# A change to a kernel

A Trainium2 kernel in raw Bass. Each change is traced through the code before it is run; then its result is given, and at the end why.

## The inputs

The reference program's inputs, by name, type and shape:

~~~text
x: float32 [16, 56, 256]
ctx_2048: float32 [16, 1500, 256]
L0_attn_w_qkv: float32 [768, 256]
L0_attn_w_out: float32 [256, 256]
L0_attn_w_c1: float32 [64, 256]
L0_attn_w_c2: float32 [1, 64]
L0_xattn_wq: float32 [256, 256]
L0_xattn_bq: float32 [256]
L0_xattn_wkv: float32 [512, 256]
L0_xattn_bkv: float32 [512]
L0_xattn_wp: float32 [256, 256]
L0_xattn_bp: float32 [256]
L0_ffn_gate_w: float32 [256, 8]
L0_ffn_gate_b: float32 [8]
L0_ffn_w1: float32 [8, 256, 1024]
L0_ffn_b1: float32 [8, 1024]
L0_ffn_w2: float32 [8, 1024, 256]
L0_ffn_b2: float32 [8, 256]
~~~

## The kernel

This version passes the check below. Parts that the changes do not touch are left out, as marked.

~~~python
from contextlib import ExitStack
import numpy as np
import concourse.bass as bass
from concourse import mybir
ALU = mybir.AluOpType
ACT = mybir.ActivationFunctionType
AX = mybir.AxisListType
F32 = mybir.dt.float32
F32R = mybir.dt.float32r
BF16 = mybir.dt.bfloat16
U32 = mybir.dt.uint32
I32 = mybir.dt.int32
B, S, D = 16, 56, 256
M = 1500
H, DH = 16, 16
E, F = 8, 1024
P = 128
CH = D // P
SP = 64
TILES = B * SP // P
HG = P // DH
PAIRS = H // 2
# ... lines 23 to 30 left out
EPS = 1e-5
ROUND = 12582912.0
# ... lines 33 to 39 left out
BANK_A = 7
def decoder_layer(nc, x_tok, x_T, ctx_T, w_qkv_T, w_out_T, wq, bq_row, w_kv_T, bk_col, bv_row, wp, bp_row,
                  gate_w, gate_b_row, w1, b1, w2, b2, rope_cos, rope_sin, head_mask, causal, ident, iota_row, sel,
                  before, valid, dump, iota_tiles, out):
    with ExitStack() as ctx:
        def sb(name, shape, dt=F32):
            return ctx.enter_context(nc.sbuf_tensor(name, shape, dt))[:]
        def sem(name):
            return ctx.enter_context(nc.semaphore(name))
        ps = ctx.enter_context(nc.psum_tensor("ps", [P, 8, 512], F32))
# ... lines 50 to 53 left out
        swp_b = sb("swp_b", [P, D])
        wpqT = sb("wpqT", [P, CH, D], BF16)
        bp_b = sb("bp_b", [P, D])
        gw_sb = sb("gw_sb", [P, CH, E])
        gb_b = sb("gb_b", [P, E])
# ... lines 59 to 63 left out
        neg_half = sb("neg_half", [P, TILES])
        x1_all = sb("x1_all", [P, TILES, D])
        o_all = sb("o_all", [P, TILES, D])
        acc = x1_all
        comb = sb("comb", [P, 2, TILES])
        slot_gather = sb("slot_gather", [P, TILES, 2], U32)
        slot_scatter = sb("slot_scatter", [P, TILES, 2], U32)
# ... lines 71 to 76 stand in the diff
            return attention.enter_context(nc.sbuf_tensor(name, shape, dt))[:]
        cos_sb = sb("cos_sb", [P, DH])
# ... lines 79 to 97 left out
        a_t2 = sb("a_t2", [P, 2 * D])
# ... lines 99 to 105 left out
        a_y = sb("a_y", [P, D])
        a_x1 = sb("a_x1", [P, D])
        a_q1 = sb("a_q1", [P, D])
# ... lines 109 to 119 left out
        a_xq = sb("a_xq", [P, D], BF16)
# ... lines 121 to 130 left out
        a_sx = sb("a_sx", [P, 1])
        a_rsx = sb("a_rsx", [P, 1])
# ... lines 133 to 138 stand in the diff
        w_t = [spare[:, 512 * n:512 * n + 512].rearrange("p (c n) -> p c n", c=CH) for n in (2, 3)]
        w_int = [spare[:, 256 * n:256 * n + 256].bitcast(BF16).rearrange("p (c n) -> p c n", c=CH) for n in (8, 9)]
        w_diag = [spare[:, 256 * n:256 * n + 256].rearrange("p (c n) -> p c n", c=CH) for n in (10, 11)]
        before32 = pr[:].rearrange("p a b -> p (a b)")[:, CH * 2 * D:CH * 2 * D + P]
        w_am = sm[:, 0:CH, 0:2]
        w_s = sm[:, CH:2 * CH, 0:2]
        w_rs = sm[:, 2 * CH:3 * CH, 0:2]
        attention.close()
# ... lines 147 to 154 stand in the diff
        e_sum = sb("e_sum", [P, GT])
        oh16 = sb("oh16", [P, TILES, E], BF16)
        idx8 = sb("idx8", [P, TILES, E], U32)
        st8 = sb("st8", [P, TILES, 6])
        mv8 = sb("mv8", [P, TILES, 2])
# ... lines 160 to 167 left out
        got = w1_sb[:, 0:2].rearrange("p e c f -> p (e c f)").rearrange("p (k t n) -> p k t n", k=2, t=TILES)
# ... lines 169 to 193 left out
        o_done = sem("o_done")
# ... lines 195 to 197 left out
        a_rope = sem("a_rope")
        a_v_done = sem("a_v_done")
        a_vb_done = sem("a_vb_done")
        a_tqk_done = sem("a_tqk_done")
        a_qkT_done = sem("a_qkT_done")
# ... lines 203 to 211 left out
        a_pT_done = sem("a_pT_done")
        a_pv_done = sem("a_pv_done")
        a_o_done = sem("a_o_done")
# ... lines 215 to 227 left out
        a_q1_done = sem("a_q1_done")
        a_q_done = sem("a_q_done")
# ... lines 230 to 239 stand in the diff
        xg_in = sem("xg_in")
        b1_in = sem("b1_in")
# ... lines 242 to 249 left out
        hT_act = sem("hT_act")
        hT_dve = sem("hT_dve")
# ... lines 252 to 259 stand in the diff
        ys_tiles = ys.rearrange("(g p) n -> g p n", p=P)
        FOR_KV = [(wkv_raw, w_kv_T), (bk_sb[:], bk_col), (bv_b[:], bv_row)]
        FOR_DEC = [(wqkv_sb[:], w_qkv_T), (cos_sb[:], rope_cos), (sin_sb[:], rope_sin), (id32[:], ident),
                   (hmask[:], head_mask), (causal_sb[:], causal), (wout_sb[:], w_out_T)]
        SMALL = [(w_nat[0], wq), (w_nat[1], wp), (bq_b[:], bq_row), (bp_b[:], bp_row), (gw_sb[:], gate_w),
                 (gb_b[:], gate_b_row), (sel_sb[:], sel), (before32, before), (valid_sb[:], valid),
                 (dump_sb[:], dump), (iota_t[:], iota_tiles), (iota8[:], iota_row)]
        def unit_slots(slot):
# ... lines 268 to 273 stand in the diff
        @block.vector
        def _(dve):
            V = nc.vector
            def quantise(src, am, s, rs, t1, dst, own, n, rows):
                shape = [P, rows, D]
                V.tensor_reduce(am, src, AX.X, ALU.max, apply_absolute_value=True).then_inc(own, 1)
                dve.wait_ge(own, n + 1)
                V.tensor_scalar(s, am, 1.0 / 127.0, 1e-8, ALU.mult, ALU.max).then_inc(own, 1)
                dve.wait_ge(own, n + 2)
                V.reciprocal(rs, s).then_inc(own, 1)
                dve.wait_ge(own, n + 3)
                V.tensor_tensor(t1, src, rs.unsqueeze(2).to_broadcast(shape), ALU.mult).then_inc(own, 1)
                dve.wait_ge(own, n + 4)
                V.tensor_scalar(t1, t1, ROUND, ROUND - 127.0, ALU.add, ALU.max).then_inc(own, 1)
                dve.wait_ge(own, n + 5)
                V.tensor_scalar(dst, t1, ROUND + 127.0, ROUND, ALU.min, ALU.subtract).then_inc(own, 1)
            V.memset(a_pace[:], 0.0).then_inc(o_done, 1)
# ... lines 291 to 293 left out
            V.tensor_tensor(wkv_lo[:], wkv_raw, wkv_hi[:].bitcast(F32), ALU.subtract).then_inc(set_dve, 1)
            def weights_to_int8(n):
                quantise(w_nat[n], w_am[:, :, n], w_s[:, :, n], w_rs[:, :, n], w_t[n], w_int[n], set_dve, 2 + 8 * n, CH)
                for c in range(CH):
                    V.tensor_scalar(w_diag[n][:, c], id32[:], w_s[:, c, n:n + 1], None, ALU.mult).then_inc(set_dve, 1)
# ... lines 299 to 334 left out
            def a_step(k, t):
# ... lines 336 to 372 left out
                elif k == 9:
# ... lines 374 to 379 left out
                    V.bn_aggr(a_mv[:], a_st[:]).then_inc(a_ln, 1)
                    dve.wait_ge(a_ln, 3 * t + 2)
                    V.tensor_scalar(a_ve[:], a_mv[:, 1:2], EPS, None, ALU.add).then_inc(a_ln, 1)
# ... lines 383 to 385 left out
                    V.tensor_scalar(a_x1, a_y, a_mv[:, 0:1], a_rstd[:], ALU.subtract, ALU.mult).then_inc(a_x1_done, 1)
                elif k == 10:
                    dve.wait_ge(a_x1_done, t + 1)
                    V.tensor_reduce(a_am[:], a_x1, AX.X, ALU.max, apply_absolute_value=True).then_inc(a_quant, 1)
                    dve.wait_ge(a_quant, 5 * t + 1)
                    V.tensor_scalar(a_sx[:], a_am[:], 1.0 / 127.0, 1e-8, ALU.mult, ALU.max).then_inc(a_quant, 1)
                    dve.wait_ge(a_quant, 5 * t + 2)
                    V.reciprocal(a_rsx[:], a_sx[:]).then_inc(a_quant, 1)
                    dve.wait_ge(a_quant, 5 * t + 3)
                    V.tensor_scalar(a_q1, a_x1, a_rsx[:], ROUND, ALU.mult, ALU.add).then_inc(a_quant, 1)
                    dve.wait_ge(a_quant, 5 * t + 4)
                    V.tensor_scalar(a_q1, a_q1, ROUND - 127.0, ROUND + 127.0, ALU.max, ALU.min).then_inc(a_quant, 1)
                    dve.wait_ge(a_quant, 5 * t + 5)
                    V.tensor_scalar(a_xq[:], a_q1, ROUND, None, ALU.subtract).then_inc(a_xq_done, 1)
                elif k == 12:
                    dve.wait_ge(a_qp_done, t + 1)
                    V.scalar_tensor_tensor(a_q1, ps[:, BANK_A, 0:D], a_sx[:], swq_b[:], ALU.mult, ALU.mult).then_inc(a_q1_done, 1)
                    dve.wait_ge(a_q1_done, t + 1)
                    V.tensor_tensor(a_q1, a_q1, bq_b[:], ALU.add).then_inc(a_q_done, 1)
                elif k == 13:
                    dve.wait_ge(a_qhi_done, t + 1)
                    V.tensor_tensor(qT_lo[:], ps[:, BANK_A, 0:D].rearrange("p (c n) -> p c n", c=CH),
                                    qT_hi[:].bitcast(F32), ALU.subtract).then_inc(a_qlo_done, 1)
            def kbd_part(j):
                dve.wait_ge(a_qkT_done, 1)
# ... lines 411 to 416 stand in the diff
                    if u % 4 == 3:
                        c = u // 4
                        if c == 0:
# ... lines 420 to 426 stand in the diff
                    if slot < PAIRS:
                        max_step(b, slot)
# ... lines 429 to 437 stand in the diff
            dve.wait_ge(ctx_hi_done, 1)
            V.tensor_tensor(ctx_lo[:, 0], ctx_raw[:, 0], ctx_hi[:, 0].bitcast(F32), ALU.subtract).then_inc(ctx_lo_done, 1)
            ctx_hi_step(0, 0, 1, True)
            dve.wait_ge(dec_in, 16 * len(FOR_DEC))
            for k in range(A_STEPS):
# ... lines 443 to 452 left out
                elif k == 7:
# ... lines 454 to 456 left out
            dve.wait_ge(a_qlo_done, 1)
            for g in range(CH):
# ... lines 459 to 502 stand in the diff
            for t in range(TILES):
                own(V.max_index(idx8[:, t], top[:, t], lg[:, t]))
            own(V.tensor_tensor(sm[:, 7], top[:, :, 1], top[:, :, 0], ALU.subtract))
            at["gaps"] = n[0]
            settle()
            own(V.tensor_copy(sm8[:, 2], idx8[:]))
            settle()
            for i, dst in enumerate((sel1, sel2)):
                own(V.tensor_tensor(dst, iota8[:].unsqueeze(1).to_broadcast([P, TILES, E]),
                                    sm8[:, 2, :, i:i + 1].to_broadcast([P, TILES, E]), ALU.is_equal))
            settle()
            for dst in (sel1, sel2):
                own(V.tensor_scalar(dst, dst, valid_sb[:], None, ALU.mult))
# ... lines 516 to 528 stand in the diff
            own(V.tensor_copy(tots, tot))
            own(V.memset(cum[:, 0], 0.0))
            settle()
            for t in range(1, TILES):
                own(V.tensor_tensor(cum[:, t], cum[:, t - 1], tots[:, t - 1], ALU.add))
# ... lines 534 to 569 left out
            def bias_step(g, first=False):
                for i in range(2):
# ... lines 572 to 576 left out
                    V.tensor_tensor(hb[:, 512 * i:512 * i + 512], ps[:, H_BANK + i], b1_row[:, 512 * i:512 * i + 512],
                                    ALU.add).then_inc(hb_done, 1)
            def around(g, left=GT, first=False):
# ... lines 580 to 589 left out
                V.tensor_tensor(y_sb[:], ps[:, Y_BANK, 0:D], b2_row[:], ALU.add).then_inc(y_ready, 1)
            bias_step(0, True)
            around(0, first=True)
            with dve.Fori(1, GT - 3) as g:
# ... lines 594 to 610 stand in the diff
                sp.dma_start(dst, src[:]).then_inc(kv_in, 16)
            def load_x(t, first=False):
                if not first:
                    sp.wait_ge(a_y_done, t)
                sp.dma_start(a_x[:], x_tok[bass.ds(t, 1)].rearrange("a p n -> (a p) n")).then_inc(x_in, 16)
                sp.dma_start(a_xT[:], x_T[bass.ds(t, 1)].rearrange("a p c n -> (a p) c n")).then_inc(x_in, 16)
            def load_ctx(b, j, c, first=False):
                if not first:
                    sp.wait_ge(ctx_lo_done, CHUNKS * b + c - 1)
                sp.dma_start(ctx_raw[:, (CHUNKS * j + c) % 2], ctx_T[bass.ds(b, 1), c].rearrange("a p c n -> (a p) c n")).then_inc(ctx_in[(CHUNKS * j + c) % 2], 16)
            load_ctx(0, 0, 0, True)
            load_x(0, True)
            for dst, src in FOR_DEC:
                sp.dma_start(dst, src[:]).then_inc(dec_in, 16)
            load_ctx(0, 0, 1, True)
            for dst, src in SMALL:
                sp.dma_start(dst, src[:]).then_inc(small_in, 16)
# ... lines 628 to 630 left out
            sp.wait_ge(set_pool, 5)
            sp.dma_start(xs_tiles.rearrange("g p n -> p g n"), zeros[:].unsqueeze(1).to_broadcast([P, GT, D])).then_inc(zeroed, 16)
            load_ctx(1, 1, 2)
            with sp.Fori(0, TILES - 1) as it:
                load_x(it + 1)
                for j in range(2):
                    for c in range(CHUNKS):
                        load_ctx(2 * it + 2 + j, j, c)
            sp.wait_ge(o_done, 1 + 2 * B)
            for e in range(E):
                sp.dma_start(w1_sb[:, e], w1[e]).then_inc(w_in, 16)
                sp.dma_start(w2_sb[:, e], w2[e]).then_inc(w_in, 16)
            def load_xg(g):
                sp.dma_start(xg[:], xs_tiles[bass.ds(g, 1)].rearrange("a p n -> (a p) n")).then_inc(xg_in, 16)
            def load_b1(g):
                e = sp.value_load(e_tab[0:1, bass.ds(g, 1)], min_val=0, max_val=E - 1)
                sp.dma_start(b1_row[:], b1[bass.ds(e, 1)].to_broadcast([P, F])).then_inc(b1_in, 16)
            def load_b2(g):
                e = sp.value_load(e_tab[0:1, bass.ds(g, 1)], min_val=0, max_val=E - 1)
                sp.dma_start(b2_row[:], b2[bass.ds(e, 1)].to_broadcast([P, D])).then_inc(b2_in, 16)
            sp.wait_ge(p_dve, at["tiles known"])
            load_b1(0)
            load_b2(0)
            sp.wait_ge(scattered, 16 * 2 * TILES)
            load_xg(0)
            sp.wait_ge(tx_done, 1)
            load_xg(1)
            sp.wait_ge(hb_done, 2)
            load_b1(1)
            sp.wait_ge(tx_done, 2)
            load_xg(2)
            def around(g, left=GT):
                if left > 2:
                    sp.wait_ge(hb_done, 2 * g + 4)
                    load_b1(g + 2)
                if left > 3:
                    sp.wait_ge(tx_done, g + 3)
                    load_xg(g + 3)
                sp.wait_ge(y_ready, g + 1)
                sp.dma_start(ys_tiles[bass.ds(g, 1)].rearrange("a p n -> (a p) n"), y_sb[:]).then_inc(y_out, 16)
                if left > 1:
                    load_b2(g + 1)
            with sp.Fori(0, GT - 3) as g:
                around(g)
# ... lines 675 to 681 stand in the diff
        @block.gpsimd
        def _(pool):
            nc.gpsimd.memset(ones[:], 1.0).then_inc(set_pool, 1)
            nc.gpsimd.memset(neg_half[:], -0.5).then_inc(set_pool, 1)
# ... lines 686 to 688 left out
            def ctx_lo_step(b, j, c, first=False):
# ... lines 690 to 693 left out
                nc.gpsimd.tensor_tensor(ctx_lo[:, k], ctx_raw[:, k], ctx_hi[:, k].bitcast(F32),
                                        ALU.subtract).then_inc(ctx_lo_done, 1)
            def kbd_step(t, batches=(0, 1)):
                pool.wait_ge(a_qkT_done, t + 1)
                for j in batches:
                    for g in range(CH):
                        nc.gpsimd.tensor_tensor(
                            a_kbd[:, j, g],
                            a_qkT[:, CH + g, SP * j:SP * j + SP].unsqueeze(1).to_broadcast([P, HG, SP]),
                            hmask[:].unsqueeze(2).to_broadcast([P, HG, SP]), ALU.mult).then_inc(a_kbd_done, 1)
# ... lines 704 to 709 stand in the diff
                if not first:
                    pool.wait_ge(s_done, PAIRS * (2 * t + j - 1))
                for src, dst in parts:
                    for g in range(CH):
                        nc.gpsimd.tensor_tensor(
                            dst[:, j, g],
                            src[:, g, SP * j:SP * j + SP].bitcast(F32).unsqueeze(1).to_broadcast([P, HG, SP]),
                            hmask[:].unsqueeze(2).to_broadcast([P, HG, SP]), ALU.mult).then_inc(qbd_done, 1)
# ... lines 718 to 725 left out
            rstd_step(0)
# ... lines 727 to 736 stand in the diff
                ctx_lo_step(2 * it + 2, 0, 2)
# ... lines 738 to 747 stand in the diff
                for k in range(2):
                    nc.gpsimd.indirect_dma_start(
# ... lines 750 to 766 stand in the diff
                return nc.scalar.copy(dst, src)
            def weights_step(n):
                act.wait_ge(set_pe, 2 * n + 1)
                copy((wqqT, wpqT)[n][:], ps[:, BANK_S + n].bitcast(BF16)[:, 0:CH * D].rearrange("p (c n) -> p c n", c=CH)).then_inc(set_act, 1)
                act.wait_ge(set_pe, 2 * n + 2)
                copy((swq_b, swp_b)[n][:], ps[:, BANK_T + n, 0:D]).then_inc(set_act, 1)
# ... lines 773 to 786 left out
            def pT_step(b, p, q):
                n = (3 * p + q) % 2
                act.wait_ge(tr_done, 3 * PAIRS * b + 3 * p + q + 1)
                copy(pT[0:MT, n], ps[0:MT, BANK_T + n].rearrange("p (t n) -> p t n", t=TPC)).then_inc(pT_outer, 1)
            def oT_step(b, half):
                act.wait_ge(pv_done, PAIRS * b + 4 * half + 4)
                copy(oT_sb[:, 4 * half:4 * half + 4], ps[:, BANK_O].rearrange("p (c n) -> p c n", c=4)).then_inc(oT_done, 1)
            def a_step(k, t):
                if k == 1:
                    act.wait_ge(a_v_done, t + 1)
                    for j in range(2):
                        for hp in range(2):
                            src = ps[SP * j:SP * j + SP, BANK_A, 0:D].rearrange("p (r h d) -> p r h d", r=PAIRS, h=2)
                            copy(a_vb[SP * hp:SP * hp + SP, :, j, DH * hp:DH * hp + DH], src[:, :, hp]).then_inc(a_vb_done, 1)
                elif k == 2:
                    act.wait_ge(a_tqk_done, t + 1)
                    copy(a_qkT, ps[:, BANK_A].rearrange("p (c n) -> p c n", c=4)).then_inc(a_qkT_done, 1)
# ... lines 804 to 806 left out
                elif k in (5, 6):
                    act.wait_ge(a_tp_done, 2 * t + k - 4)
                    copy(a_pT[:, 4 * (k - 5):4 * (k - 5) + 4], ps[:, BANK_A].rearrange("p (c n) -> p c n", c=4)).then_inc(a_pT_done, 1)
                elif k == 8:
                    act.wait_ge(a_to_done, t + 1)
                    copy(a_oT, ps[:, BANK_A, 0:D].rearrange("p (c n) -> p c n", c=CH)).then_inc(a_oT_done, 1)
                elif k == 9:
                    act.wait_ge(a_x1_done, t + 1)
                    copy(x1_all[:, bass.ds(t, 1)].rearrange("p a n -> p (a n)"), a_x1).then_inc(a_x1_kept, 1)
                elif k == 11:
                    act.wait_ge(a_txq_done, t + 1)
                    copy(a_xqT[:], ps[:, BANK_A].bitcast(BF16)[:, 0:D].rearrange("p (c n) -> p c n", c=CH)).then_inc(a_xqT_done, 1)
# ... lines 819 to 830 stand in the diff
                    if slot < PAIRS:
                        exp_step(b, j, slot)
                    elif units_on:
                        exp_step(b + 1, 1 - j, 0)
                    if not hurry:
                        units(b + 1, 1 - j, early)
                    pT_step(b, slot - 1, 2)
                    if t_next is not None:
                        a_step(A_AT.get(PAIRS * j + slot, -1), t_next)
                    units(b + 1, 1 - j, late)
                oT_step(b, 1)
            act.wait_ge(kv_in, 16 * len(FOR_KV))
            for k in range(A_STEPS):
                if k < UNITS:
                    units(0, 0, [k])
                a_step(k, 0)
# ... lines 847 to 863 stand in the diff
                act.wait_ge(tx_done, g + 1)
                copy(xgT[:], ps[:, XG_BANK, 0:D].rearrange("p (c n) -> p c n", c=CH)).then_inc(xgT_done, 1)
# ... lines 866 to 868 left out
            def around(g, left=GT):
                act.wait_ge(th_done, 2 * g + 1)
                copy(hT[:, 0:4], ps[:, TH_BANK].rearrange("p (f n) -> p f n", f=4)).then_inc(hT_act, 1)
# ... lines 872 to 883 left out
        def _(pe):
            mm = nc.tensor.matmul
            def transpose(dst, src, n):
                return nc.tensor.transpose(dst, src, (id16 if src.dtype == BF16 else id32)[0:n, 0:n])
# ... lines 888 to 960 left out
            def a_step(k, t, first=False):
                A = ps[:, BANK_A]
# ... lines 963 to 989 left out
                elif k in (5, 6):
                    pe.wait_ge(a_exp_done, t + 1)
                    if k == 6:
                        pe.wait_ge(a_pT_done, 2 * t + 1)
# ... lines 994 to 997 left out
                elif k == 7:
                    pe.wait_ge(a_pT_done, 2 * t + 2)
# ... lines 1000 to 1002 left out
                elif k == 8:
                    pe.wait_ge(a_o_done, 2 * t + 2)
# ... lines 1005 to 1017 left out
                elif k == 12:
                    pe.wait_ge(a_xqT_done, t + 1)
                    for c in range(CH):
                        last = mm(A[:, 0:D], a_xqT[:, c], wqqT[:, c], start=(c == 0), stop=(c == CH - 1))
                    last.then_inc(a_qp_done, 1)
                elif k == 13:
                    pe.wait_ge(a_q_done, t + 1)
# ... lines 1025 to 1031 stand in the diff
                    elif units_on:
                        scores(b + 1, 1 - j, 0)
                    early, late = unit_slots(slot) if units_on else ([], [])
                    if slot > 1:
# ... lines 1036 to 1047 stand in the diff
                    for u in late:
                        unit(b + 1, 1 - j, u)
                o_back(b)
            pe.wait_ge(set_dve, 2)
            pe.wait_ge(set_pool, 5)
            for k in range(A_STEPS):
# ... lines 1054 to 1057 left out
                a_step(k, 0, True)
                if k in (4, 6):
# ... lines 1060 to 1095 stand in the diff
            mm(ps[:, 6, 0:TILES * E], ones16[:], choices, start=True, stop=True).then_inc(p_pe, 1)
            def expert_of(g):
                return pe.value_load(e_tab[0:1, bass.ds(g, 1)], min_val=0, max_val=E - 1)
# ... lines 1099 to 1201 left out
~~~

## The check

Each version is built for the chip and then run in the instruction-level simulator with its race detector on. The run must end, and the outputs must be finite and agree with the reference within bounds. A version can fail by a data race, a semaphore race, a deadlock, NaN or inf, wrong values, a read of memory that it has not written, or a refusal by the build. The simulator fills memory that was never written with NaN and refuses most reads of bytes that still belong to an earlier tile. The race detector takes semaphore waits and drains, with what follows from them, as order. Queue order serves between TensorE's matmuls and transposes, except in the row-tile case below; on another engine it does not order a compute instruction's write after an earlier compute instruction's read, whatever the distance. It also counts as data races, when nothing orders them, two engines on one PSUM bank and 32-partition quadrant, reads included; two matmuls from different row tiles of one tiling mode into one bank and quadrant; and two Pool instructions in which different Q7 cores both read or both write the same 16 partitions, the cores being counted from each operand's start partition. A wait on an engine's compute instruction covers its earlier compute instructions. Most reads of SBUF or PSUM bytes last written under another tensor's name are refused, padding included.

## Change 1, to the kernel above

~~~diff
--- before.py
+++ after.py
@@ -71,6 +71,7 @@
         e_tab = sb("e_tab", [P, GT], I32)
         sm = sb("sm", [P, 16, TILES])
         zeros = sb("zeros", [P, D])
+        lg_all = sb("lg_all", [P, TILES, E])
         whole = sb
         attention = ExitStack()
         def sb(name, shape, dt=F32):
@@ -133,6 +134,17 @@
         negmax = sb("negmax", [P, 2])
         sumexp = sb("sumexp", [P, 2, PAIRS])
         rsum = sb("rsum", [P, 2, PAIRS])
+        b_am = sb("b_am", [P, 1])
+        b_s = sb("b_s", [P, 1])
+        b_rs = sb("b_rs", [P, 1])
+        b_st = sb("b_st", [P, 6])
+        b_mv = sb("b_mv", [P, 2])
+        b_ve = sb("b_ve", [P, 1])
+        b_rstd = sb("b_rstd", [P, 1])
+        b_pace = sb("b_pace", [P, 1])
+        b_q, b_oq, b_y, b_x2 = a_q1, a_xq, a_y, a_x1
+        b_x2T = a_t2[:, 0:D].rearrange("p (c n) -> p c n", c=CH)
+        b_oqT = a_t2[:, D:D + P].bitcast(BF16).rearrange("p (c n) -> p c n", c=CH)
         wkv_raw = pr[:].rearrange("p a b -> p (a b)")[:, 0:CH * 2 * D].rearrange("p (c n) -> p c n", c=CH)
         spare = v_sb[:, 1].rearrange("p b c -> p (b c)")
         w_nat = [spare[:, 512 * n:512 * n + 512].rearrange("p (c n) -> p c n", c=CH) for n in (0, 1)]
@@ -147,8 +159,6 @@
         sb = whole
         w1_sb = sb("w1_sb", [P, E, CH, F])
         w2_sb = sb("w2_sb", [P, E, FT, D])
-        f_oq = sb("f_oq", [P, TILES, D], BF16)
-        f_oqT = sb("f_oqT", [P, TILES, CH, P], BF16)
         x2T = sb("x2T", [P, CH, TILES, P])
         sm8 = sb("sm8", [P, 16, TILES, E])
         e_cmp = sb("e_cmp", [P, GT, E])
@@ -230,10 +240,23 @@
         a_tq_done = sem("a_tq_done")
         a_qhi_done = sem("a_qhi_done")
         a_qlo_done = sem("a_qlo_done")
+        b_grid = sem("b_grid")
+        b_oq_done = sem("b_oq_done")
+        b_toq_done = sem("b_toq_done")
+        b_oqT_done = sem("b_oqT_done")
+        b_p_done = sem("b_p_done")
+        b_sum = sem("b_sum")
+        b_ln = sem("b_ln")
+        b_rstd_done = sem("b_rstd_done")
+        b_x2_done = sem("b_x2_done")
+        b_x2_kept = sem("b_x2_kept")
+        b_tx2_done = sem("b_tx2_done")
+        b_x2T_done = sem("b_x2T_done")
+        b_gate_done = sem("b_gate_done")
+        b_lg_done = sem("b_lg_done")
         p_dve = sem("p_dve")
         p_pe = sem("p_pe")
         p_act = sem("p_act")
-        p_pool = sem("p_pool")
         w_in = sem("w_in")
         zeroed = sem("zeroed")
         scattered = sem("scattered")
@@ -252,8 +275,11 @@
         m2_done = sem("m2_done")
         y_ready = sem("y_ready")
         gathered = [sem(f"gathered{t}") for t in range(TILES)]
-        f_dve = sem("f_dve")
-        f_pool = sem("f_pool")
+        f_sum = sem("f_sum")
+        f_stat = sem("f_stat")
+        f_var = sem("f_var")
+        f_rstd = sem("f_rstd")
+        f_out = sem("f_out")
         xs = nc.dram_tensor("xs", (DUMP + 2 * TILES * P, D), F32).ap()
         ys = nc.dram_tensor("ys", (GT * P, D), F32).ap()
         xs_tiles = xs[0:DUMP].rearrange("(g p) n -> g p n", p=P)
@@ -268,6 +294,7 @@
             edges = [0, 2, 3, 5, 6, 8, 10, 11, UNITS]
             us = list(range(edges[slot - 1], edges[slot]))
             return (us[:1], us[1:]) if slot < PAIRS else ([], us)
+        B_SLOTS = {1: 0, 3: 1, 4: 2, 7: 3, 8: 4, 9: 5}
         A_AT = {s: s - 1 for s in range(1, 1 + A_STEPS)}
         block = ctx.enter_context(nc.Block())
         at = {}
@@ -411,6 +438,45 @@
                 for g in range(CH):
                     V.tensor_tensor(a_kbd[:, j, g], a_qkT[:, CH + g, SP * j:SP * j + SP].unsqueeze(1).to_broadcast([P, HG, SP]),
                                     hmask[:].unsqueeze(2).to_broadcast([P, HG, SP]), ALU.mult).then_inc(a_kbd_done, 1)
+            def b_step(k, t):
+                if k == 2:
+                    dve.wait_ge(b_p_done, t + 1)
+                    V.scalar_tensor_tensor(b_y, ps[:, BANK_A, 0:D], b_s[:], swp_b[:], ALU.mult, ALU.mult).then_inc(b_sum, 1)
+                elif k == 5:
+                    dve.wait_ge(b_gate_done, t + 1)
+                    V.tensor_tensor(lg_all[:, bass.ds(t, 1)].rearrange("p a e -> p (a e)"), ps[:, BANK_A, 0:E], gb_b[:],
+                                    ALU.add).then_inc(b_lg_done, 1)
+                    dve.wait_ge(b_x2_kept, t + 1)
+            def b_tail(k, t):
+                if k == 0:
+                    dve.wait_ge(o_done, 1 + 4 * (t + 1))
+                    o = o_all[:, bass.ds(t, 1)].rearrange("p a n -> p (a n)")
+                    V.tensor_reduce(b_am[:], o, AX.X, ALU.max, apply_absolute_value=True).then_inc(b_grid, 1)
+                    dve.wait_ge(b_grid, 5 * t + 1)
+                    V.tensor_scalar(b_s[:], b_am[:], 1.0 / 127.0, 1e-8, ALU.mult, ALU.max).then_inc(b_grid, 1)
+                    dve.wait_ge(b_grid, 5 * t + 2)
+                    V.reciprocal(b_rs[:], b_s[:]).then_inc(b_grid, 1)
+                    dve.wait_ge(b_grid, 5 * t + 3)
+                    V.tensor_scalar(b_q, o, b_rs[:], ROUND, ALU.mult, ALU.add).then_inc(b_grid, 1)
+                    dve.wait_ge(b_grid, 5 * t + 4)
+                    V.tensor_scalar(b_q, b_q, ROUND - 127.0, ROUND + 127.0, ALU.max, ALU.min).then_inc(b_grid, 1)
+                    dve.wait_ge(b_grid, 5 * t + 5)
+                    V.tensor_scalar(b_oq[:], b_q, ROUND, None, ALU.subtract).then_inc(b_oq_done, 1)
+                elif k == 2:
+                    dve.wait_ge(b_sum, 3 * t + 1)
+                    V.tensor_tensor(b_y, b_y, bp_b[:], ALU.add).then_inc(b_sum, 1)
+                    dve.wait_ge(b_sum, 3 * t + 2)
+                    V.tensor_tensor(b_y, b_y, x1_all[:, bass.ds(t, 1)].rearrange("p a n -> p (a n)"), ALU.add).then_inc(b_sum, 1)
+                    dve.wait_ge(b_sum, 3 * t + 3)
+                    V.bn_stats(b_st[:], b_y).then_inc(b_ln, 1)
+                    dve.wait_ge(b_ln, 3 * t + 1)
+                    V.memset(b_pace[:], 0.0)
+                    V.bn_aggr(b_mv[:], b_st[:]).then_inc(b_ln, 1)
+                    dve.wait_ge(b_ln, 3 * t + 2)
+                    V.tensor_scalar(b_ve[:], b_mv[:, 1:2], EPS, None, ALU.add).then_inc(b_ln, 1)
+                elif k == 3:
+                    dve.wait_ge(b_rstd_done, t + 1)
+                    V.tensor_scalar(b_x2, b_y, b_mv[:, 0:1], b_rstd[:], ALU.subtract, ALU.mult).then_inc(b_x2_done, 1)
             def unit_steps(b, j, us, ctx_on):
                 for u in us:
                     unit_step(b, j, u)
@@ -420,7 +486,7 @@
                             ctx_hi_step(b, j, 2)
                         elif ctx_on:
                             ctx_hi_step(b + 1, 1 - j, c - 1)
-            def batch(b, j, t, t_next, units_on):
+            def batch(b, j, t, t_next, units_on, t_before):
                 ctx_on = t_next is not None
                 for slot in range(1, PAIRS + 1):
                     early, late = unit_slots(slot) if units_on else ([], [])
@@ -429,9 +495,14 @@
                     elif units_on:
                         max_step(b + 1, 0)
                     pT_step(b, slot - 1)
+                    bk = B_SLOTS.get(PAIRS * j + slot, -1)
+                    if t_before is not None:
+                        b_step(bk, t_before)
                     unit_steps(b + 1, 1 - j, early, ctx_on)
                     if t_next is not None:
                         a_step(A_AT.get(PAIRS * j + slot, -1), t_next)
+                    if t_before is not None:
+                        b_tail(bk, t_before)
                     unit_steps(b + 1, 1 - j, late, ctx_on)
                 o_step(b, j, t)
             ctx_hi_step(0, 0, 0, True)
@@ -459,44 +530,24 @@
                 V.tensor_tensor(qbd_lo[:, 0, g], qT_lo[:, g, 0:SP].bitcast(F32).unsqueeze(1).to_broadcast([P, HG, SP]),
                                 hmask[:].unsqueeze(2).to_broadcast([P, HG, SP]), ALU.mult).then_inc(qbd_done, 1)
             max_step(0, 0)
-            with dve.Fori(0, TILES - 1) as it:
-                batch(2 * it, 0, it, it + 1, True)
-                batch(2 * it + 1, 1, it, it + 1, True)
-            batch(B - 2, 0, TILES - 1, None, True)
-            batch(B - 1, 1, TILES - 1, None, False)
+            batch(0, 0, 0, 1, True, None)
+            batch(1, 1, 0, 1, True, None)
+            with dve.Fori(1, TILES - 1) as it:
+                batch(2 * it, 0, it, it + 1, True, it - 1)
+                batch(2 * it + 1, 1, it, it + 1, True, it - 1)
+            batch(B - 2, 0, TILES - 1, None, True, TILES - 2)
+            batch(B - 1, 1, TILES - 1, None, False, TILES - 2)
+            for k in range(6):
+                b_step(k, TILES - 1)
+                b_tail(k, TILES - 1)
             n = [0]
             def own(ins):
                 ins.then_inc(p_dve, 1)
                 n[0] += 1
-            def settle(k=None):
-                dve.wait_ge(p_dve, n[0] if k is None else k)
-            dve.wait_ge(o_done, 1 + 2 * B)
-            quantise(o_all[:], sm[:, 0], sm[:, 1], sm[:, 9], o_all[:], f_oq[:], p_dve, 0, TILES)
-            n[0] = at["integers"] = 6
-            for t in range(TILES):
-                dve.wait_ge(p_pe, TILES + t + 1)
-                own(V.scalar_tensor_tensor(o_all[:, t], ps[:, 4 + t % 4, 0:D], sm[:, 1, t:t + 1], swp_b[:], ALU.mult, ALU.mult))
-            settle()
-            own(V.tensor_tensor(o_all[:], o_all[:], bp_b[:].unsqueeze(1).to_broadcast([P, TILES, D]), ALU.add))
-            settle()
-            own(V.tensor_tensor(o_all[:], o_all[:], x1_all[:], ALU.add))
-            settle()
-            for t in range(TILES):
-                own(V.bn_stats(st8[:, t], o_all[:, t]))
-            settle()
-            for t in range(TILES):
-                own(V.bn_aggr(mv8[:, t], st8[:, t]))
-            settle()
-            own(V.tensor_scalar(sm[:, 2], mv8[:, :, 1], EPS, None, ALU.add))
-            at["variances"] = n[0]
-            dve.wait_ge(p_pool, 1)
-            for t in range(TILES):
-                own(V.tensor_scalar(acc[:, t], o_all[:, t], mv8[:, t, 0:1], sm[:, 3, t:t + 1], ALU.subtract, ALU.mult))
-            dve.wait_ge(p_pe, 4 * TILES)
-            lg, top, sel1, sel2, slots = sm8[:, 0], sm8[:, 1], sm8[:, 3], sm8[:, 4], sm8[:, 5]
-            own(V.tensor_tensor(lg, ps[:, 4, 0:TILES * E].rearrange("p (t e) -> p t e", e=E),
-                                gb_b[:].unsqueeze(1).to_broadcast([P, TILES, E]), ALU.add))
-            settle()
+            def settle():
+                dve.wait_ge(p_dve, n[0])
+            dve.wait_ge(b_lg_done, TILES)
+            lg, top, sel1, sel2, slots = lg_all, sm8[:, 1], sm8[:, 3], sm8[:, 4], sm8[:, 5]
             for t in range(TILES):
                 own(V.max(top[:, t], lg[:, t]))
             settle()
@@ -516,13 +567,13 @@
             settle()
             own(V.tensor_tensor(oh16[:], sel1, sel2, ALU.add))
             at["choices"] = n[0]
-            dve.wait_ge(p_act, 2 * TILES + 1)
+            dve.wait_ge(p_act, 1)
             own(V.tensor_scalar(sm[:, 10], sm[:, 8], 1.0, None, ALU.add))
             settle()
             own(V.reciprocal(comb[:, 0], sm[:, 10]))
             settle()
             own(V.tensor_tensor(comb[:, 1], sm[:, 8], comb[:, 0], ALU.mult))
-            dve.wait_ge(p_pe, 4 * TILES + 2)
+            dve.wait_ge(p_pe, 2)
             tot = ps[:, 6, 0:TILES * E].rearrange("p (t e) -> p t e", e=E)
             rank = ps[:, 5, 0:TILES * E].rearrange("p (t e) -> p t e", e=E)
             tots, cum = sm8[:, 6], sm8[:, 7]
@@ -594,17 +645,24 @@
                 around(g)
             for left in (3, 2, 1):
                 around(GT - left, left)
+            def normalise(t):
+                dve.wait_ge(f_rstd, t + 1)
+                V.tensor_scalar(o_all[:, t], acc[:, t], mv8[:, t, 0:1], sm[:, 5, t:t + 1],
+                                ALU.subtract, ALU.mult).then_inc(f_out, 1)
             for t in range(TILES):
                 dve.wait_ge(gathered[t], 32)
                 for k in range(2):
-                    V.scalar_tensor_tensor(acc[:, t], got[:, k, t], comb[:, k, t:t + 1], acc[:, t], ALU.mult, ALU.add).then_inc(f_dve, 1)
-                    dve.wait_ge(f_dve, 3 * t + k + 1)
-                V.bn_stats(st8[:, t], acc[:, t]).then_inc(f_dve, 1)
-            dve.wait_ge(f_dve, 3 * TILES)
-            for t in range(TILES):
-                V.bn_aggr(mv8[:, t], st8[:, t]).then_inc(f_dve, 1)
-            dve.wait_ge(f_dve, 4 * TILES)
-            V.tensor_scalar(sm[:, 4], mv8[:, :, 1], EPS, None, ALU.add).then_inc(f_dve, 1)
+                    V.scalar_tensor_tensor(acc[:, t], got[:, k, t], comb[:, k, t:t + 1], acc[:, t], ALU.mult, ALU.add).then_inc(f_sum, 1)
+                    dve.wait_ge(f_sum, 2 * t + k + 1)
+                V.bn_stats(st8[:, t], acc[:, t]).then_inc(f_stat, 1)
+                dve.wait_ge(f_stat, 2 * t + 1)
+                V.bn_aggr(mv8[:, t], st8[:, t]).then_inc(f_stat, 1)
+                dve.wait_ge(f_stat, 2 * t + 2)
+                V.tensor_scalar(sm[:, 4, t:t + 1], mv8[:, t, 1:2], EPS, None, ALU.add).then_inc(f_var, 1)
+                if t >= 3:
+                    normalise(t - 3)
+            for t in range(TILES - 3, TILES):
+                normalise(t)
         @block.sync
         def _(sp):
             for dst, src in FOR_KV:
@@ -675,7 +733,7 @@
             for left in (3, 2, 1):
                 around(GT - left, left)
             for t in range(TILES):
-                sp.wait_ge(f_pool, 1 + 1 + t)
+                sp.wait_ge(f_out, t + 1)
                 for j in range(2):
                     sp.dma_start(out[2 * t + j], o_all[SP * j:SP * j + S, t]).then_inc(out_done, 16)
             sp.wait_ge(out_done, 16 * B)
@@ -704,6 +762,9 @@
             def rstd_step(t):
                 pool.wait_ge(a_ln, 3 * t + 3)
                 nc.gpsimd.tensor_tensor(a_rstd[:], a_ve[:], neg_half[:, 0:1], ALU.pow).then_inc(a_rstd_done, 1)
+            def b_rstd_step(t):
+                pool.wait_ge(b_ln, 3 * t + 3)
+                nc.gpsimd.tensor_tensor(b_rstd[:], b_ve[:], neg_half[:, 0:1], ALU.pow).then_inc(b_rstd_done, 1)
             def qbd_step(t, j, first=False, parts=((qT_hi, qbd_hi), (qT_lo, qbd_lo))):
                 if j == 0:
                     pool.wait_ge(a_qlo_done, t + 1)
@@ -727,10 +788,12 @@
             qbd_step(0, 0, True, ((qT_hi, qbd_hi),))
             pool.wait_ge(qbd_done, 4)
             qbd_step(0, 1, True)
-            with pool.Fori(0, TILES - 1) as it:
+            def iteration(it, t_before):
                 ctx_lo_step(2 * it + 1, 1, 1)
                 kbd_step(it + 1)
                 ctx_lo_step(2 * it + 1, 1, 2)
+                if t_before is not None:
+                    b_rstd_step(t_before)
                 ctx_lo_step(2 * it + 2, 0, 0)
                 ctx_lo_step(2 * it + 2, 0, 1)
                 rstd_step(it + 1)
@@ -738,10 +801,13 @@
                 qbd_step(it + 1, 0)
                 ctx_lo_step(2 * it + 3, 1, 0)
                 qbd_step(it + 1, 1)
+            iteration(0, None)
+            with pool.Fori(1, TILES - 1) as it:
+                iteration(it, it - 1)
             ctx_lo_step(B - 1, 1, 1)
             ctx_lo_step(B - 1, 1, 2)
-            pool.wait_ge(p_dve, at["variances"])
-            nc.gpsimd.tensor_tensor(sm[:, 3], sm[:, 2], neg_half[:], ALU.pow).then_inc(p_pool, 1)
+            b_rstd_step(TILES - 2)
+            b_rstd_step(TILES - 1)
             pool.wait_ge(zeroed, 16)
             pool.wait_ge(p_dve, at["slots"])
             for t in range(TILES):
@@ -750,17 +816,18 @@
                         out=xs, out_offset=bass.IndirectOffsetOnAxis(ap=slot_scatter[:, t, k:k + 1], axis=0),
                         in_=acc[:, t], in_offset=None).then_inc(scattered, 16)
             pool.wait_ge(y_out, 16 * GT)
+            def last_rstd(t):
+                pool.wait_ge(f_var, t + 1)
+                nc.gpsimd.tensor_tensor(sm[:, 5, t:t + 1], sm[:, 4, t:t + 1], neg_half[:, 0:1], ALU.pow).then_inc(f_rstd, 1)
             for t in range(TILES):
                 for k in range(2):
                     nc.gpsimd.indirect_dma_start(
                         out=got[:, k, t], out_offset=None, in_=ys,
                         in_offset=bass.IndirectOffsetOnAxis(ap=slot_gather[:, t, k:k + 1], axis=0)).then_inc(gathered[t], 16)
-            pool.wait_ge(f_dve, 4 * TILES + 1)
-            nc.gpsimd.tensor_tensor(sm[:, 5], sm[:, 4], neg_half[:], ALU.pow).then_inc(f_pool, 1)
-            pool.wait_ge(f_pool, 1)
-            for t in range(TILES):
-                nc.gpsimd.tensor_scalar(o_all[:, t], acc[:, t], mv8[:, t, 0:1], sm[:, 5, t:t + 1],
-                                        ALU.subtract, ALU.mult).then_inc(f_pool, 1)
+                if t >= 3:
+                    last_rstd(t - 3)
+            for t in range(TILES - 3, TILES):
+                last_rstd(t)
         @block.scalar
         def _(act):
             def copy(dst, src):
@@ -819,12 +886,22 @@
                 elif k == 13:
                     act.wait_ge(a_tq_done, t + 1)
                     copy(qT_hi[:], ps[:, BANK_A, 0:D].rearrange("p (c n) -> p c n", c=CH)).then_inc(a_qhi_done, 1)
-            def batch(b, j, t_next, units_on):
+            def b_step(k, t):
+                if k == 1:
+                    act.wait_ge(b_toq_done, t + 1)
+                    copy(b_oqT, ps[:, BANK_A].bitcast(BF16)[:, 0:D].rearrange("p (c n) -> p c n", c=CH)).then_inc(b_oqT_done, 1)
+                elif k == 4:
+                    act.wait_ge(b_tx2_done, t + 1)
+                    copy(b_x2T, ps[:, BANK_A, 0:D].rearrange("p (c n) -> p c n", c=CH)).then_inc(b_x2T_done, 1)
+                    copy(acc[:, bass.ds(t, 1)].rearrange("p a n -> p (a n)"), b_x2).then_inc(b_x2_kept, 1)
+            def batch(b, j, t_next, units_on, t_before):
                 for slot in range(1, PAIRS + 1):
                     early, late = unit_slots(slot) if units_on else ([], [])
                     if slot == PAIRS // 2 + 1:
                         oT_step(b, 0)
                     pT_step(b, slot - 1, 0)
+                    if t_before is not None:
+                        b_step(B_SLOTS.get(PAIRS * j + slot, -1), t_before)
                     hurry = early and late and late[0] % 4 == 1
                     if hurry:
                         units(b + 1, 1 - j, early)
@@ -847,17 +924,15 @@
                 if k in (4, 6):
                     weights_step(k // 2 - 2)
             exp_step(0, 0, 0)
-            with act.Fori(0, TILES - 1) as it:
-                batch(2 * it, 0, it + 1, True)
-                batch(2 * it + 1, 1, it + 1, True)
-            batch(B - 2, 0, None, True)
-            batch(B - 1, 1, None, False)
-            for t in range(TILES):
-                act.wait_ge(p_pe, t + 1)
-                copy(f_oqT[:, t], ps[:, t % 4].bitcast(BF16)[:, 0:D].rearrange("p (c n) -> p c n", c=CH)).then_inc(p_act, 1)
-            for t in range(TILES):
-                act.wait_ge(p_pe, 2 * TILES + t + 1)
-                copy(x2T[:, :, t], ps[:, t % 4, 0:D].rearrange("p (c n) -> p c n", c=CH)).then_inc(p_act, 1)
+            batch(0, 0, 1, True, None)
+            batch(1, 1, 1, True, None)
+            with act.Fori(1, TILES - 1) as it:
+                batch(2 * it, 0, it + 1, True, it - 1)
+                batch(2 * it + 1, 1, it + 1, True, it - 1)
+            batch(B - 2, 0, None, True, TILES - 2)
+            batch(B - 1, 1, None, False, TILES - 2)
+            for k in range(6):
+                b_step(k, TILES - 1)
             act.wait_ge(p_dve, at["gaps"])
             nc.scalar.activation(sm[:, 8], sm[:, 7], ACT.Exp).then_inc(p_act, 1)
             def xgT_step(g):
@@ -1025,7 +1100,41 @@
                     for c in range(CH):
                         last = transpose(A[:, P * c:P * c + P], a_q1[:, P * c:P * c + P], P)
                     last.then_inc(a_tq_done, 1)
-            def batch(b, j, t_next, units_on):
+            def b_step(k, t, beside=False):
+                A = ps[:, BANK_A]
+                if k == 1:
+                    if beside:
+                        pe.wait_ge(a_rope, t + 3)
+                        pe.wait_ge(a_vb_done, 4 * t + 12)
+                    pe.wait_ge(b_oq_done, t + 1)
+                    for c in range(CH):
+                        last = transpose(A.bitcast(BF16)[:, P * c:P * c + P], b_oq[:, P * c:P * c + P], P)
+                    last.then_inc(b_toq_done, 1)
+                elif k == 2:
+                    if beside:
+                        pe.wait_ge(a_qkT_done, t + 3)
+                    pe.wait_ge(b_oqT_done, t + 1)
+                    for c in range(CH):
+                        last = mm(A[:, 0:D], b_oqT[:, c], wpqT[:, c], start=(c == 0), stop=(c == CH - 1))
+                    last.then_inc(b_p_done, 1)
+                elif k == 4:
+                    if beside:
+                        pe.wait_ge(a_pT_done, 2 * t + 6)
+                    pe.wait_ge(b_x2_done, t + 1)
+                    for c in range(CH):
+                        last = transpose(A[:, P * c:P * c + P], b_x2[:, P * c:P * c + P], P)
+                    last.then_inc(b_tx2_done, 1)
+                elif k == 5:
+                    if beside:
+                        pe.wait_ge(a_o_done, 2 * t + 6)
+                    pe.wait_ge(b_x2T_done, t + 1)
+                    for c in range(CH):
+                        last = mm(A[:, 0:E], b_x2T[:, c], gw_sb[:, c], start=(c == 0), stop=(c == CH - 1))
+                    last.then_inc(b_gate_done, 1)
+            def b_over(k, t):
+                if k in (1, 2, 4, 5):
+                    pe.wait_ge({1: b_oqT_done, 2: b_sum, 4: b_x2T_done, 5: b_lg_done}[k], 3 * t + 1 if k == 2 else t + 1)
+            def batch(b, j, t_next, units_on, t_before):
                 for slot in range(1, PAIRS + 1):
                     if slot < PAIRS:
                         scores(b, j, slot)
@@ -1036,12 +1145,17 @@
                         pv(b, j, slot - 2, 2)
                     tr(b, slot - 1, 0)
                     tr(b, slot - 1, 1)
+                    bk = B_SLOTS.get(PAIRS * j + slot, -1)
+                    if t_before is not None:
+                        b_step(bk, t_before, t_next is not None)
                     for u in early:
                         unit(b + 1, 1 - j, u)
                     pv(b, j, slot - 1, 0)
                     tr(b, slot - 1, 2)
                     pv(b, j, slot - 1, 1)
                     if t_next is not None:
+                        if t_before is not None:
+                            b_over(bk, t_before)
                         a_step(A_AT.get(PAIRS * j + slot, -1), t_next)
                     if slot == PAIRS:
                         pv(b, j, PAIRS - 1, 2)
@@ -1060,36 +1174,15 @@
                     weights_step(k // 2 - 2)
             pe.wait_ge(set_act, 4)
             scores(0, 0, 0, True)
-            with pe.Fori(0, TILES - 1) as it:
-                batch(2 * it, 0, it + 1, True)
-                batch(2 * it + 1, 1, it + 1, True)
-            batch(B - 2, 0, None, True)
-            batch(B - 1, 1, None, False)
-            pe.wait_ge(p_dve, at["integers"])
-            for t in range(TILES):
-                if t >= 4:
-                    pe.wait_ge(p_act, t - 3)
-                for c in range(CH):
-                    last = transpose(ps[:, t % 4].bitcast(BF16)[:, P * c:P * c + P], f_oq[:, t, P * c:P * c + P], P)
-                last.then_inc(p_pe, 1)
-            for t in range(TILES):
-                pe.wait_ge(p_act, t + 1)
-                if t >= 4:
-                    pe.wait_ge(p_dve, at["integers"] + t - 3)
-                for c in range(CH):
-                    last = mm(ps[:, 4 + t % 4, 0:D], f_oqT[:, t, c], wpqT[:, c], start=(c == 0), stop=(c == CH - 1))
-                last.then_inc(p_pe, 1)
-            for t in range(TILES):
-                pe.wait_ge(p_dve, at["variances"] + t + 1)
-                pe.wait_ge(p_act, TILES + max(0, t - 3))
-                for c in range(CH):
-                    last = transpose(ps[:, t % 4, P * c:P * c + P], acc[:, t, P * c:P * c + P], P)
-                last.then_inc(p_pe, 1)
-            for t in range(TILES):
-                pe.wait_ge(p_act, TILES + t + 1)
-                for c in range(CH):
-                    last = mm(ps[:, 4, E * t:E * t + E], x2T[:, c, t], gw_sb[:, c], start=(c == 0), stop=(c == CH - 1))
-                last.then_inc(p_pe, 1)
+            batch(0, 0, 1, True, None)
+            batch(1, 1, 1, True, None)
+            with pe.Fori(1, TILES - 1) as it:
+                batch(2 * it, 0, it + 1, True, it - 1)
+                batch(2 * it + 1, 1, it + 1, True, it - 1)
+            batch(B - 2, 0, None, True, TILES - 2)
+            batch(B - 1, 1, None, False, TILES - 2)
+            for k in range(6):
+                b_step(k, TILES - 1)
             pe.wait_ge(p_dve, at["choices"])
             choices = oh16[:].rearrange("p t e -> p (t e)")
             mm(ps[:, 5, 0:TILES * E], before16[:], choices, start=True, stop=True).then_inc(p_pe, 1)
~~~

### Trace

1. The diff in order.
- `lg_all` joins the whole-kernel buffers (8·8·4 = 256 B). `b_am` to `b_pace` join the attention group, and `b_q, b_oq, b_y, b_x2` alias `a_q1, a_xq, a_y, a_x1`. `b_x2T` and `b_oqT` lie in `a_t2`.
- `f_oq` and `f_oqT` go. Semaphores `b_*` and `f_sum` to `f_out` arrive; `p_pool`, `f_dve`, `f_pool` go.
- Vector: `b_step`/`b_tail`, `batch` with `t_before`, the first tile peeled, the old out-projection block removed, `p_pe`/`p_act` counts rebased, per-tile final norm.
- Sync: the output wait becomes `f_out`. Pool: `b_rstd_step`, `last_rstd`. Scalar and PE: `b_step`, `b_over` on `BANK_A`.

2. Shapes and operands. `a_t2` has 512 fp32 columns. `b_x2T` takes 256 (2·128), and `b_oqT` takes 128 fp32 columns = 256 bf16 (2·128). Both fit and do not overlap. The matmul takes bf16 `b_oqT` and `wpqT`; Pool touches only SBUF. The operands are legal.

3. Does `BANK_A` collide in a middle trip, it=3, t=2, with `a_step` on tile 4?
- Slot 3: PE waits `a_rope` ≥ 5, `a_vb_done` ≥ 20 = 4·5 and `b_oq_done` ≥ 3, then transposes. `b_over` waits `b_oqT_done` ≥ 3 before `a_step(2)`.
- Slot 4: `a_qkT_done` ≥ 5 frees the bank. `b_over` waits `b_sum` ≥ 7, the first of three increments for tile 2, before `a_step(3)`.
- Slot 8: `a_pT_done` ≥ 10 = 2·5, then `b_x2_done` ≥ 3. `b_over` waits `b_x2T_done`.
- Slot 9: `a_o_done` ≥ 10, then `b_lg_done` ≥ 3 before `a_step(8)`.

The increments per tile of `a_rope` are on lines left out. The bank is ordered as far as the printed lines go.

4. In the last pair `beside` is False. `b_step(1, 6)` waits `b_oq_done`, a Vector instruction later than the `a_qlo_done` read of `BANK_A`, so it covers that read. Steps 2, 4 and 5 wait on `b_oqT_done`, `b_x2_done` (after the Vector read of the product) and `b_x2T_done`. These close the bank too.

5. Do the aliases collide inside the loop?
- `b_q` at slot 1 follows PE's read of `a_q1` at `k == 13`: Vector waited `a_qhi_done`, which follows `a_tq_done`.
- `a_xq` is rewritten at slot 11, after Vector waited `b_p_done`.
- `b_x2` at slot 7 follows Scalar's copy of `a_x1`, since the later Scalar increment `a_qhi_done` covers it.
- `a_x1` is rewritten at slot 10, after `b_gate_done` and `dve.wait_ge(b_x2_kept, t + 1)`.
- `a_t2` is next written at slot 1 of the next trip, after the same `b_gate_done`.

Inside the loop the aliases hold.

6. Deadlock over Pool? Pool runs `ctx_lo_step(2 * it + 1, 1, 2)`, fed by unit 3 in slot 3, then `b_rstd_step`, fed by `b_tail(2)` in slot 4, then `ctx_lo_step(2 * it + 2, 0, 0)`, fed by unit 7 in slot 5. Vector needs `b_rstd_done` only in slot 7. The order matches. PE issues each `b_step` before the early units for which Scalar and Vector wait afterwards, so no cycle shows.

7. Counts. `o_done` ends at 1 + 2·16 = 33, and `1 + 4 * (t + 1)` with t=7 is 33; t=0 gives 5. `p_pe` reaches 2 with the two `choices` matmuls, `p_act` reaches 1 with the Exp. `f_sum` waits 2t+k+1 for k=0,1, ending at 16; `f_stat` waits 2t+1 and 2t+2, ending at 16. Pool's `last_rstd(0)` after gather 3 needs `gathered[0]` only. The counts agree.

8. What bounds the lifetime of the attention buffers? `attention.close()` releases them, and `w1_sb` and `w2_sb` are the first allocations afterwards: 8·2·1024·4 = 65,536 B and 8·8·256·4 = 65,536 B per partition. They cover the first 131,072 B of the region where attention began. The loads are guarded by an unchanged line: `sp.wait_ge(o_done, 1 + 2 * B)`, then `sp.dma_start(w1_sb[:, e], w1[e])`. Before the change the code after the last `o_step` used `o_all`, `f_oq`, `sm` and `mv8`, none of them in the attention group.

9. Which attention buffers live on once `o_done` is 33? After `batch(B - 1, ...)` come `for k in range(6): b_step(k, TILES - 1); b_tail(k, TILES - 1)`. `b_tail(0, 7)` itself waits for `o_done` ≥ 33, the very condition that frees Sync. It then writes `b_am`, `b_s`, `b_q` (= `a_q1`) and `b_oq` (= `a_xq`). PE reads `a_xq`, Scalar writes `a_t2`, Vector uses `a_y` and `a_x1`, and PE reads `b_x2T`. Is any wait of Sync behind these? Between that wait and the 16 weight loads nothing else appears, so nothing orders the DMA writes with these accesses.

10. Do the bytes overlap? The offsets of `a_t2`, `a_y`, `a_x1`, `a_q1` and `a_xq` depend on the sizes in lines 79 to 97, left out. The aliases escape only if all of them lie past the first 128 KiB of the region. The Trainium skill's SBUF page gives about 208 KiB usable per partition. `x1_all`, `o_all` (8 KiB each) and the other whole-kernel buffers precede the region, while `v_sb`, `pr` and the `a_*` temporaries share what is left. `a_t2` is declared about twenty names after the start and many names follow it, so an offset under 128 KiB is much the likelier. Even past that mark, later post-attention buffers may lie over the same bytes, though Vector writes some of those in order.

11. The remaining places, briefly. `x1_all[:, t]` is read by `b_tail(2)` before Scalar rewrites it as `acc[:, t]` behind `b_tx2_done`. `o_all[:, t]` is rewritten by `normalise` long after its read. `lg_all` is written for all tiles before `b_lg_done` ≥ 8. These are ordered.

12. Forecast. The loop, the bank and the counts hold on the printed lines. The weight loads start on `o_done` = 33 while the last tile's out-projection still works in attention memory now under `w1_sb`/`w2_sb`. The expected first failure is an unordered pair between a Sync DMA write and a Vector, Scalar or PE access. A refused read of foreign bytes or wrong values could follow from the same spot. The doubt left is the hidden offsets.

Verdict before the run: it fails with a data race (chance of passing: 10 in 100).

### Result

The version failed with a data race.

~~~text
RaceCondition: Single-core race (core 0)
WRITE(a_t2) without proper synchronization with prior op WRITE(w2_sb) that updates w_in to 64, but this WRITE only waited on w_in >= 0. The prior op is SDMA packets on HWDGE queue of SP (qSPDynamicHW) engines 0,1,2,3,4,5,6,7,8,9,10,11,12,13,14,15 (#90 on engine 0).
Prior Instruction I-1511 :  SP DMACopy out=[dt.float32@w2_sb_set+2048:[[16384, 128], [1, 2048]]] in=[dt.float32@w2_set+262144:[[2048, 128], [1, 2048]]] queue=qSPDynamicHW mode=Copy oob_is_err=True cce_op=AluOpType.bypass single_packet=False ant_dge_precooked=True  update:S[w_in]+=16
Current Instruction I-2658 : ACT TensorCopy wait:S[b_toq_done]>=8 out=[dt.bfloat16@a_t2_set+512:[[1024, 128], [1, 256]]] in=[dt.bfloat16@ps_set+7168:[[8192, 128], [1, 256]]]  update:S[b_oqT_done]++1
~~~

## Trying a fix

Step 9 found it: the prior write is Sync's fourth load, `w2_sb` for `e` = 1 (`w_in` 64); the current write is Scalar's `b_oqT` copy for tile 7 (`b_toq_done` 8). Sync must also await the last Scalar and PE uses, `b_x2_kept` and `b_gate_done`.

~~~diff
--- before.py
+++ after.py
@@ -696,4 +696,6 @@
                         load_ctx(2 * it + 2 + j, j, c)
             sp.wait_ge(o_done, 1 + 2 * B)
+            sp.wait_ge(b_x2_kept, TILES)
+            sp.wait_ge(b_gate_done, TILES)
             for e in range(E):
                 sp.dma_start(w1_sb[:, e], w1[e]).then_inc(w_in, 16)
~~~

`b_x2_kept` at 8 follows the last Scalar read and, through `b_tx2_done` and `b_x2_done`, the Vector and Pool uses; `b_gate_done` at 8 adds PE's read of `b_x2T`. Both counts end at 8, and no tile work awaits the weight loads, so no cycle shows. Vector already waits for both before its later buffers. The remaining risk is a second fault in the final normalisation or in left-out lines, which the run had not reached. Chance of passing: 87 in 100.

The patched version passed the check.

The pass confirms the two added waits in the simulator; the patched version was not run on a chip. The patch cures the fault but orders more than needed: `w1_sb` precedes `w2_sb`, which lies over `a_t2`, and the tail's other attention buffers are declared after `a_t2`. Waiting after the `w1` loads would likely do. Given up is the overlap of the last tile's tail with those loads. The two waits were not tested singly.

## Why change 1 failed

The deciding rule is the check's: accesses to the same bytes by a DMA and an engine, at least one of them a write, need an order made by semaphore waits or drains. Before the change `sp.wait_ge(o_done, 1 + 2 * B)` gave it, since the printed code after the last `o_step` used no attention buffer.

A chip would be open to harm (not run): the Trainium skill's architecture page calls unsynchronised access to one memory a real hazard. Here expert 1's weights or the tile's integers could be overwritten.

The trace in hindsight. Step 9 decided it: it saw that `b_tail(0, 7)` waits for the same 33 that frees Sync, and listed "Scalar writes `a_t2`" among the unguarded accesses. Step 8 gave the layout, 65,536 B each, and the message's row of 16384 fp32 elements for `w2_sb` agrees.

Step 10 rested on left-out lines for the offset; the message settles it for `a_t2`, which lies under `w2_sb`, inside the first 131,072 B. Its remark that Vector writes some of the later buffers "in order" also leans on left-out declarations, and step 5's next writer of `a_t2` on a left-out body. The patched version supports steps 3 to 7 for the simulator: their bank, alias and count lines are unchanged there.

To carry over. When work is moved into scratch memory that is later freed and reallocated, list every last access of that scratch, tail iterations included, and check that each write of a new owner is ordered after the last accesses to the bytes that it overwrites.
